# A change to a kernel

A Trainium2 kernel in raw Bass. Each change is traced through the code before it is run; then its result is given, and at the end why.

## The inputs

From the reference program:

~~~python
kernel_name = 'mk_vit_tower_d1_tok_img1024_r4_0c5a11'
~~~

The reference program's inputs, by name, type and shape:

~~~text
x: float32 [16, 3, 96, 96]
L0_tok_weight: float32 [256, 768]
L0_tok_class_token: float32 [1, 1, 256]
L0_tok_pos_embedding: float32 [1, 1, 256]
L0_attn_Wqkv: float32 [256, 768]
L0_attn_Wout: float32 [256, 256]
L0_attn_bout: float32 [256]
L0_ffn_w_q: float32 [256, 512]
L0_ffn_w_k: float32 [256, 512]
L0_ffn_w_gate: float32 [256, 64]
L0_ffn_value_experts: float32 [8, 8, 256, 64]
L0_ffn_output_experts: float32 [8, 8, 64, 256]
~~~

## The kernel

This version passes the check below. Parts that the changes do not touch are left out, as marked.

~~~python
from contextlib import ExitStack
import numpy as np
import concourse.bass as bass
from concourse import mybir
from concourse.alu_op_type import AluOpType as ALU
ACT = mybir.ActivationFunctionType
AX = mybir.AxisListType.X
F32 = mybir.dt.float32
F32R = mybir.dt.float32r
BF16 = mybir.dt.bfloat16
U8 = mybir.dt.uint8
P = 128
B, CH, IMG, PATCH = 16, 3, 96, 16
# ... lines 14 to 19 stand in the diff
DC = DIN // P
T = B * S
GI = 3
G = -(-B // GI)
R = GI * S
RL = -(-R // 16) * 16
# ... lines 26 to 31 stand in the diff
JP = 4
RT = 2
JS = JP // RT
BI = 4
NB = B // BI
UN = KC * BI
NH2, DH2, NE = 8, 64, 8
C2 = NH2 // 2
QR = DH2 + S
# ... lines 41 to 45 left out
TI = [range(t * P // S, (min((t + 1) * P, T) - 1) // S + 1) for t in range(NT)]
TI_MAX = max(len(i) for i in TI)
# ... lines 48 to 53 left out
for _n, _k in (("ident", 128), ("cos", S), ("sin", S), ("par", 4 + JS), ("keep", S), ("cbias", S),
# ... lines 55 to 58 left out
def shape_constants():
# ... lines 60 to 64 left out
    i = ((r % DH1) // 2).astype(np.float32)
    theta = np.power(np.float32(10000.0), np.float32(-2.0) * (i - np.float32(1.0)) / np.float32(DH1))
# ... lines 67 to 69 left out
    scale2 = DH2 ** -0.5
    put("par", np.stack([(r // DH1) % 2 == 0, (r // DH1) % 2 == 1, (r < DH2) * scale2, (r >= DH2) * scale2]
                    + [r // 32 % JS == j for j in range(JS)], 1))
    k2 = np.arange(S)
    key = r % DH2
    put("keep", ((key < S)[:, None] & (key[:, None] <= k2[None, :])).astype(np.float32))
    put("cbias", np.where((k2[None, :] > (r % DH2)[:, None]) & (r % DH2 < S)[:, None], -BIG, 0.0).astype(np.float32))
    put("blk2", ((key < S)[:, None] & ((r // DH2)[:, None] == np.arange(32)[None, :] // DH1)).astype(np.float32))
# ... lines 78 to 92 left out
def vit_block(nc, x, tokw, vecs, consts, wqkv, wout, w2, ve, oe, mask_rows, out):
    with ExitStack() as ctx:
        def sem(name):
            return ctx.enter_context(nc.semaphore(name))
        def sbuf(stack, name, shape, dt=F32, side="left"):
            return stack.enter_context(nc.sbuf_tensor(name, shape, dt, side=side))
        cst = sbuf(ctx, "cst", [P, NCONST])
        ident_bf = sbuf(ctx, "ident_bf", [P, P], BF16)
        gate_sel = sbuf(ctx, "gate_sel", [NH2 * NE, NH2, DH2], F32R)
        ones = sbuf(ctx, "ones", [P, P])
        half_neg = sbuf(ctx, "half_neg", [P, GI])
        h = sbuf(ctx, "h", [R, G, D])
        W2C = 2 * NH2 * DH2 + NH2 * NE
        w2s = ExitStack()
        w2hi = sbuf(w2s, "w2hi", [P, KC, W2C], F32R, "right")
        w2lo = sbuf(w2s, "w2lo", [P, KC, W2C], F32R, "right")
        NVR = 2
        veraw = sbuf(ctx, "veraw", [P, NVR, KC, NH2 * DH2])
        vehi = sbuf(ctx, "vehi", [P, NVR, KC, NH2 * DH2], F32R)
        velo = sbuf(ctx, "velo", [P, NVR, KC, NH2 * DH2], F32R)
        stat6 = sbuf(ctx, "stat6", [R, 2, 6])
        mv = sbuf(ctx, "mv", [R, 2, G, 2])
        lnv = sbuf(ctx, "lnv", [R, 2, G])
        rstd = sbuf(ctx, "rstd", [R, 2, G])
        xhat = sbuf(ctx, "xhat", [R, 2, D])
        first = ExitStack()
# ... lines 119 to 130 stand in the diff
        NQB = 3
        qb = sbuf(tok, "qb", [R, NQB, DIN], BF16)
        NQT = 4
        qT = sbuf(tok, "qT", [P, NQT, DC, R + 1], BF16)
# ... lines 135 to 137 left out
        wqraw = sbuf(tok, "wqraw", [P, NW, KC, D])
# ... lines 139 to 141 left out
        msq = sbuf(tok, "msq", [R, G])
        rrms = sbuf(tok, "rrms", [R, G])
        amc = sbuf(tok, "amc", [R, G])
        iam = sbuf(tok, "iam", [R, G])
# ... lines 146 to 160 stand in the diff
        ed = sbuf(soft, "ed", [QR, RT, KC, BI, JS, S], F32, "right")
        rden = sbuf(soft, "rden", [P, UN * S], F32, "right")
        yT = sbuf(soft, "yT", [P, KC, TP], F32, "right")
        soft.close()
        first.close()
        last = ctx
        v2 = sbuf(last, "v2", [P, NT, NH2, DH2])
        x2hi = sbuf(ctx, "x2hi", [P, KC, TP], F32R)
        x2lo = sbuf(ctx, "x2lo", [P, KC, TP], F32R)
        h1T = sbuf(last, "h1T", [P, KC, TP])
        ez = sbuf(last, "ez", [P, NT, NH2 * NE])
# ... lines 172 to 181 left out
        sc = sbuf(last, "sc", [QR, 2, C2 * GI, S])
        pe2 = sbuf(last, "pe2", [QR, 2, C2 * GI, S])
        mx2 = sbuf(last, "mx2", [QR, 2, C2 * GI])
        sm2 = sbuf(last, "sm2", [QR, 2, C2 * GI])
        rs2 = sbuf(last, "rs2", [QR, 2, C2 * GI])
        prob = sbuf(last, "prob", [QR, C2, T])
        ptb = sbuf(last, "ptb", [P, NT, NH2, TI_MAX, S])
        yo = sbuf(last, "yo", [P, KC, 2, HALF])
        qk = ExitStack()
        q2 = sbuf(qk, "q2", [P, C2, T])
        k2 = sbuf(qk, "k2", [P, C2, T])
        qk.close()
        NOR, NOE = 4, 2
        def oe_units(name, n, dt):
            return [sbuf(last, f"{name}{u}", [P, OEU, D], dt) for u in n]
        late = range(NOE, NOR)
        oeraw, oehi, oelo = oe_units("oeraw", [1], F32), oe_units("oehi", late, F32R), oe_units("oelo", late, F32R)
# ... lines 199 to 203 left out
        w2s.close()
        NGR = 3
        ot = sbuf(last, "ot", [P, T], F32, "right")
        oT = sbuf(last, "oT", [P, 2, 2, T], F32R, "right")
        gx = sbuf(last, "gx", [P, NGR, 2, 2, HALF], F32R, "right")
        ps = ctx.enter_context(nc.psum_tensor("ps", [P, 8, 512], F32))
# ... lines 210 to 212 left out
        ve_in = [sem(f"ve_in{e}") for e in range(NVR)]
        oe_in = [sem(f"oe_in{e}") for e in range(NOR)]
        mask_out = sem("mask_out")
        mask_in = [sem(f"mask_in{w}") for w in range(NMR)]
# ... lines 217 to 223 stand in the diff
            v2_ready oT_hi oThi_ready oTlo_ready g_ready main_ps oehi_ready oelo_ready acc_done out_ready qchain lnchain""".split()
        sm = {n: sem(n) for n in names}
        def cols(name, rows=P):
            a, b = _C[name]
            return cst[0:rows, a:b]
        def images(g):
            return min(GI, B - g * GI)
        def split3(pe, o, lhi, llo, rhi, rlo, start, stop):
            pe.matmul(o, llo, rhi, start=start, stop=False)
            pe.matmul(o, lhi, rlo, start=False, stop=False)
            return pe.matmul(o, lhi, rhi, start=False, stop=stop)
        NVI = 4
        NV = B // NVI
        def qk_set(hf, c):
            return [("qk", hf, c, kind) for kind in range(2)]
# ... lines 239 to 247 stand in the diff
            return RSTEPS * (len([j for j in PJ[:n] if j[0] == "qk"]) // 2) + 2
        QK2 = [(hf, c, kind) for hf in range(2) for c in range(C2) for kind in "kq"]
        PV_AT = 1
        PVB = [4 + 2 * ((c - 1) % 2) for c in range(C2)]
        NOP = (NB - 1) * BI * S // R
# ... lines 253 to 268 left out
        TILE_G = [TI[t][-1] // GI for t in range(NT)]
# ... lines 270 to 275 left out
        START = [("turn", 0), ("turn", 1), ("total", 0), ("bias", 0), ("turn", 2), ("embed", 0), ("turn", 3), ("embed", 1),
                 ("turn", 4), ("embed", 2), ("turn", 5), ("x", 0), ("embed", 3), ("x", 1), ("embed", 4), ("x", 2),
                 ("embed", 5), ("x", 3), ("job", 0), ("x", 4), ("job", 1), ("x", 5), ("job", 2), ("job", 3)]
        NSTART = len([w for w in START if w[0] == "job"])
        block = ctx.enter_context(nc.Block())
        @block.sync
        def _(sp):
# ... lines 283 to 295 left out
            sp.dma_start(w2raw[:], w2).then_inc(w2_in, 16)
# ... lines 297 to 309 left out
            def mask_load(w):
# ... lines 311 to 313 left out
                for p_ in range(2):
                    r0 = (2 * c + p_) * NE + e
                    sp.dma_start(maskb[p_ * DH2:(p_ + 1) * DH2, w % NMR],
                                 bcast(mask_rows[r0:r0 + MEU], 0, DH2)).then_inc(mask_in[w % NMR], 16)
# ... lines 318 to 339 left out
                for hf in range(2):
                    sp.wait_ge(sm["out_ready"], 2 * m + hf + 1)
                    sp.dma_start(out[m, :, hf], yo[:, m, hf]).then_inc(out_done, 16)
# ... lines 343 to 353 stand in the diff
                                   ALU.subtract).then_inc(sm["wqlo_ready"], 1)
            for g in range(G):
                pool.wait_ge(sm["sq_done"], g + 1)
                s_ = slice(g, g + 1)
# ... lines 358 to 363 stand in the diff
                pool.wait_ge(sm["w2hi_ready"], n + 1)
                part = slice(n % 2 * W2C // 2, (n % 2 + 1) * W2C // 2)
                pool.tensor_tensor(w2lo[:, n // 2, part], w2raw[:, n // 2, part], w2hi[:, n // 2, part].bitcast(F32),
                                   ALU.subtract).then_inc(sm["w2lo_ready"], 1)
# ... lines 368 to 373 left out
            for g in range(G - 1):
                if g < NW:
                    pool.wait_ge(sm["xhat_ready"], g + 1)
# ... lines 377 to 386 stand in the diff
            pool.wait_ge(sm["en_ready"], 2 * 2)
            w2_lo(0)
            pool.wait_ge(sm["en_ready"], 2 * 3)
# ... lines 390 to 393 left out
            def ve_lo(e):
# ... lines 395 to 397 left out
                pool.tensor_tensor(velo[:, e % NVR], veraw[:, e % NVR], vehi[:, e % NVR].bitcast(F32),
                                   ALU.subtract).then_inc(sm["velo_ready"], 1)
            for g in range(GI):
                rstd_of(1, g)
            pool.wait_ge(sm["x2lo_ready"], GI)
            ve_lo(0)
            for g in range(GI, G):
# ... lines 405 to 407 left out
            def less_max(g):
                k, n = g % 2, C2 * images(g)
                pool.wait_ge(sm["sc_ready"], g + 1)
                pool.tensor_tensor(sc[:, k, 0:n], sc[:, k, 0:n], bcast(mx2[:, k, 0:n], 2, S),
                                   ALU.subtract).then_inc(sm["sub_ready"], 1)
            def probabilities(g):
                k, ni = g % 2, images(g)
                n = C2 * ni
                pool.wait_ge(sm["rs_ready"], g + 1)
                pool.tensor_tensor(prob[:, :, g * R:g * R + ni * S].rearrange("p c (i s) -> p c i s", s=S),
                                   pe2[:, k, 0:n].rearrange("p (c i) s -> p c i s", c=C2),
                                   bcast(rs2[:, k, 0:n].rearrange("p (c i) -> p c i", c=C2), 3, S),
                                   ALU.mult).then_inc(sm["p2_ready"], 1)
            def oe_lo(u):
                pool.wait_ge(sm["oehi_ready"], u + 1)
                pool.tensor_tensor(oelo[u % NOR][:], oeraw[RAW[u]][:], oehi[u % NOR][:].bitcast(F32),
                                   ALU.subtract).then_inc(sm["oelo_ready"], 1)
            for n in range(NJ):
# ... lines 426 to 433 left out
                if n >= LAST:
                    e, t, h0, h1 = JOBS[n]
                    m, hs = TROWS[t], slice(h0, h1)
                    pool.wait_ge(sm["sel_ready"], n - NT + 1)
                    pool.tensor_tensor(v2[0:m, t, hs], v2[0:m, t, hs], bcast(gtop[0:m, t, hs], 2, DH2),
                                       ALU.mult).then_inc(sm["v2_ready"], 1)
        @block.scalar
        def _(act):
# ... lines 442 to 447 left out
            def round_up(g):
                act.wait_ge(sm["qpar"], g + 1)
                act.activation(xp[0:R, g], xp[0:R, g], ACT.Copy, bias=ROUND,
                               scale=qsc[:, g:g + 1]).then_inc(sm["yround_ready"], 1)
            def quantised_T(g):
                act.wait_ge(sm["qT_ps"], g + 1)
                if g >= NQT:
                    act.wait_ge(sm["proj_ps"], g - NQT + 1)
                src = ps[:, g % 2, :].bitcast(BF16)[:, 0:DC * (R + 1)].rearrange("p (c t) -> p c t", c=DC)
# ... lines 457 to 464 stand in the diff
                act.activation(wqhi[:, b], wqraw[:, b], ACT.Copy).then_inc(sm["wqhi_ready"], 1)
            def w2_hi(n):
                part = slice(n % 2 * W2C // 2, (n % 2 + 1) * W2C // 2)
                act.wait_ge(w2_in, 16)
                act.activation(w2hi[:, n // 2, part], w2raw[:, n // 2, part], ACT.Copy).then_inc(sm["w2hi_ready"], 1)
            def proj_read(n):
                what, a, c, kind = PJ[n]
                act.wait_ge(sm["proj1_ps"], n + 1)
                if what == "qk":
# ... lines 474 to 480 stand in the diff
                else:
                    if a == 0:
                        act.wait_ge(sm["vblk_zero"], 1)
                    for ii in range(2):
                        src = ps[DH2 * ii:DH2 * ii + S, PJB[n], :].rearrange("p (i a x) -> p i a x", a=2, x=P)
                        for p_ in range(2):
                            dst = vblk[DH2 * p_:DH2 * p_ + S, NVI * a + ii:NVI * (a + 1):2, :, p_]
                            ins = act.activation(dst, src[:, :, p_].rearrange("p i (h d) -> p i h d", d=DH1), ACT.Copy)
                ins.then_inc(sm["act_read"], 1)
            def bias_rows():
                act.wait_ge(sm["bias_ps"], 1)
                act.activation(biasb[:], ps[0:R, 7, :].rearrange("p (a d) -> p a d", a=2),
                               ACT.Copy).then_inc(sm["bias_sb"], 1)
# ... lines 494 to 503 left out
            act.activation(tern[:], tw[:], ACT.Copy, bias=-ROUND).then_inc(sm["tern_ready"], 1)
# ... lines 505 to 515 left out
            quantised_T(5)
            x1_hi(0)
            wq_hi(2)
            x1_hi(1)
# ... lines 520 to 530 stand in the diff
                if kind == 1 and b >= 1:
                    act.wait_ge(sm["den_ps"], b)
                for t in range(2):
                    act.wait_ge(sm["s_ps"], 4 * b + 2 * kind + t + 1)
                    src = ps[0:QR, 2 * t:2 * t + 2, 0:KC * 2 * JS * S]
                    if kind == 0:
                        dst = en[:, b % 2, t].rearrange("p r c i j s -> p r (c i j s)")
                    else:
# ... lines 539 to 561 stand in the diff
                    act.wait_ge(sm["ve_ps"], NT * (e - NVR + 1))
                act.activation(vehi[:, e % NVR], veraw[:, e % NVR], ACT.Copy).then_inc(sm["vehi_ready"], 1)
# ... lines 564 to 570 stand in the diff
            def x2_hi(g):
                act.wait_ge(sm["x2T_ps"], g + 1)
                src = ps[:, 2 + g % 2, 0:2 * KC * R].rearrange("p (a c t) -> p a c t", a=2, c=KC)
                act.activation(h1T[:, :, g * R:(g + 1) * R], src[:, 1], ACT.Copy)
                act.activation(x2hi[:, :, g * R:(g + 1) * R], src[:, 0], ACT.Copy).then_inc(sm["x2hi_ready"], 1)
            def exp_gate(t):
                act.wait_ge(sm["gate_ps"], t + 1)
                act.activation(ez[0:TROWS[t], t], ps[0:TROWS[t], t % 2, 0:NH2 * NE], ACT.Exp,
                               scale=-1.0).then_inc(sm["ez_ready"], 1)
            def qk2_evac(n):
                hf, c, kind = QK2[n]
                act.wait_ge(sm["qk2_ps"], n + 1)
                src, col = ps[:, 4 + n % 4, 0:HALF], slice(hf * HALF, (hf + 1) * HALF)
                if kind == "k":
                    act.activation(k2[:, c, col], src, ACT.Copy).then_inc(sm["qk2_ready"], 1)
                else:
                    act.activation(q2[:, c, col], src, ACT.Copy, scale=DH2 ** -0.5).then_inc(sm["qk2_ready"], 1)
            for kind, n in D_ORDER:
                if kind == "turn":
                    x2_hi(n)
                elif kind == "gate":
                    exp_gate(n)
                elif kind == "qk":
                    qk2_evac(n)
            def first_expert(g):
                act.wait_ge(sm["ve_ps"], g + 1)
                act.activation(v2[0:TROWS[g], g].rearrange("p a b -> p (a b)"), ps[0:TROWS[g], 4 + g % 4, :],
                               ACT.Copy).then_inc(sm["sel0_ready"], 1)
            def exp2(g):
# ... lines 600 to 602 left out
                n = C2 * images(g)
                act.activation(pe2[:, g % 2, 0:n], sc[:, g % 2, 0:n], ACT.Exp).then_inc(sm["e2_ready"], 1)
            def gmT_evac(g):
                act.wait_ge(sm["gmT_ps"], g + 1)
                act.activation(gmThi[:, g * P:g * P + TROWS[g]], ps[0:NH2 * NE, g % 2, 0:TROWS[g]],
                               ACT.Copy).then_inc(sm["gmThi_ready"], 1)
            def spread_p(t):
                m = TROWS[t]
                act.wait_ge(sm["pt_ps"], t + 1)
                src = ps[0:m, t % 2, :].rearrange("p (h s) -> p h s", h=NH2)[:, :, 0:S]
                for j in range(len(TI[t])):
                    ins = act.activation(ptb[0:m, t, :, j], src, ACT.Copy,
                                         scale=cols("blk", m)[:, t * TI_MAX + j:t * TI_MAX + j + 1])
                ins.then_inc(sm["ptb_ready"], 1)
            def oe_hi(u):
# ... lines 618 to 620 left out
                act.activation(oehi[u % NOR][:], oeraw[RAW[u]][:], ACT.Copy).then_inc(sm["oehi_ready"], 1)
# ... lines 622 to 625 left out
            for n in range(2 * C2):
                c, hf = n // 2, n % 2
                act.wait_ge(sm["gateb_ps"], n + 1)
                act.activation(gateb[:, c, hf * HALF:(hf + 1) * HALF], ps[:, hf, 0:HALF],
                               ACT.Copy).then_inc(sm["gateb_ready"], 1)
# ... lines 631 to 639 left out
            def oT_hi(c):
# ... lines 641 to 643 left out
                act.activation(oT[:, c % 2, 0], ot[:], ACT.Copy).then_inc(sm["oThi_ready"], 1)
# ... lines 645 to 649 left out
        def _(dve):
# ... lines 651 to 659 left out
            def quant_scales(groups):
                def each(op):
                    for g in groups:
                        op(slice(g, g + 1)).then_inc(sm["qchain"], 1)
# ... lines 664 to 667 left out
                each(lambda s_: dve.tensor_scalar(amc[:, s_], amax[:, s_], rrms[:, s_], Q_EPS, ALU.mult, ALU.max))
                each(lambda s_: dve.reciprocal(iam[:, s_], amc[:, s_]))
                for g in groups:
                    s_ = slice(g, g + 1)
                    dve.scalar_tensor_tensor(out=qsc[:, s_], in0=rrms[:, s_], scalar=127.0, in1=iam[:, s_],
                                             op0=ALU.mult, op1=ALU.mult).then_inc(sm["qpar"], 1)
            def quantised(g):
# ... lines 675 to 677 left out
                dve.tensor_scalar(qb[:, g % NQB], xp[0:R, g], ROUND, 127.0, ALU.subtract,
# ... lines 679 to 684 left out
            def ln_apply(which, g):
# ... lines 686 to 689 left out
                dve.tensor_scalar(xhat[:, g % 2], h[:, g], mv[:, which, g, 0:1], rstd[:, which, g:g + 1],
                                  ALU.subtract, ALU.mult).then_inc(sm["xhat_ready"], 1)
            def embed(g):
# ... lines 693 to 695 left out
                    dve.wait_ge(sm["dqs_ready"], 1)
                step("h0_ready", dve.scalar_tensor_tensor(
                    out=h[:, g], in0=ps[0:R, 2 + g % 2, 0:D], scalar=dqs[:, g:g + 1], in1=biasb[:, 0],
                    op0=ALU.mult, op1=ALU.add))
# ... lines 700 to 708 stand in the diff
            quant_scales([0])
            absmax(1)
            quantised(0)
            quant_scales([1])
# ... lines 713 to 716 left out
            step("wscale", dve.tensor_scalar(small[:, 1:2], ps[:, 6, 0:1], 1.0 / (D * DIN), Q_EPS, ALU.mult, ALU.max))
            step("wscale", dve.reciprocal(small[:, 2:3], small[:, 1:2]))
            step("clip_t", dve.tensor_scalar(tw[:], tw[:], small[:, 2:3], 1.0, ALU.mult, ALU.min))
# ... lines 720 to 725 left out
            step("wscale", dve.tensor_scalar(small[:, 3:4], small[:, 1:2], 1.0 / 127.0, None, ALU.mult))
# ... lines 727 to 729 left out
            dve.tensor_scalar(dqs[:], amc[:], small[0:R, 3:4], None, ALU.mult).then_inc(sm["dqs_ready"], 1)
# ... lines 731 to 749 left out
            x1_lo(4)
            x1_lo(5)
            def rope(r):
# ... lines 753 to 785 stand in the diff
                if b:
                    dve.wait_ge(sm["yT_ready"], b)
                dve.wait_ge(sm["den_ps"], b + 1)
                dve.reciprocal(rden[:], ps[:, 5 + 2 * (b % 2), 0:UN * S]).then_inc(sm["rden_ready"], 1)
            def normalise(b):
                dve.wait_ge(sm["rden_ready"], b + 1)
                dve.wait_ge(sm["pv_ps"], b + 1)
                dve.tensor_tensor(yT[:, :, b * BI * S:(b + 1) * BI * S],
                                  ps[:, 4 + 2 * (b % 2), 0:UN * S].rearrange("p (c t) -> p c t", c=KC),
                                  rden[:].rearrange("p (c t) -> p c t", c=KC), ALU.mult).then_inc(sm["yT_ready"], 1)
# ... lines 796 to 808 left out
            def x2_lo(g):
                dve.wait_ge(sm["x2hi_ready"], g + 1)
                tc = slice(g * R, (g + 1) * R)
                dve.tensor_tensor(x2lo[:, :, tc], ps[:, 2 + g % 2, 0:KC * R].rearrange("p (c t) -> p c t", c=KC),
                                  x2hi[:, :, tc].bitcast(F32), ALU.subtract).then_inc(sm["x2lo_ready"], 1)
# ... lines 814 to 833 left out
            def gates(tiles):
                m, n, w = TROWS[tiles[0]], len(tiles), slice(tiles[0], tiles[-1] + 1)
# ... lines 836 to 839 left out
                top, first = gtop[0:m, w].rearrange("p t h -> p (t h)"), grk[0:m, 0:n].rearrange("p t h -> p (t h)")
# ... lines 841 to 844 left out
                step("gchain", dve.tensor_tensor(eq, eq, bcast(cols("rank", m), 1, n * NH2), ALU.mult))
                step("gchain", dve.tensor_reduce(first, eq, AX, ALU.max))
                step("gchain", dve.tensor_tensor(hot, eq, bcast(first, 2, NE), ALU.is_equal))
                dve.tensor_tensor(heads(gm[0:m, w]), hot, gt, ALU.mult).then_inc(sm["gm_ready"], 1)
            def row_max(g):
                k, n = g % 2, C2 * images(g)
# ... lines 851 to 853 left out
                for p_ in range(2):
                    rows = slice(DH2 * p_, DH2 * p_ + S)
                    src = ps[rows, 2 + p_, 0:n * S].rearrange("p (u s) -> p u s", s=S)
                    step("schain", dve.tensor_tensor(sc[rows, k, 0:n], src, bcast(cols("cbias")[rows], 1, n), ALU.add))
                dve.tensor_reduce(mx2[:, k, 0:n], sc[:, k, 0:n], AX, ALU.max).then_inc(sm["sc_ready"], 1)
            def row_sum(g):
                k, n = g % 2, C2 * images(g)
# ... lines 861 to 865 left out
            def gate_halves(t):
                dve.wait_ge(sm["gmThi_ready"], t + 1)
                tc, m = slice(t * P, t * P + TROWS[t]), TROWS[t]
                dve.tensor_tensor(gmTlo[:, tc], ps[0:NH2 * NE, t % 2, 0:m], gmThi[:, tc].bitcast(F32),
                                  ALU.subtract).then_inc(sm["gmTlo_ready"], 1)
                dve.tensor_scalar(maskT[:, tc], gmThi[:, tc].bitcast(F32), 0.0, None,
                                  ALU.is_gt).then_inc(sm["maskT_ready"], 1)
            def select(n):
# ... lines 874 to 880 left out
                dve.copy_predicated(v2[0:m, t, h0:h1], bcast(onehot[0:m, t, h0:h1, e], 2, DH2),
                                    ps[0:m, JBANK[n], 0:(h1 - h0) * DH2].rearrange("p (a b) -> p a b", b=DH2)).then_inc(
                    sm["sel_ready"], 1)
            def first_chunk(hf):
                col = slice(hf * HALF, (hf + 1) * HALF)
# ... lines 886 to 891 left out
                dve.tensor_tensor(gx[:, 0, 0, hf], maskb[:, 0, 0, col], oT[:, 0, 0, col].bitcast(F32),
                                  ALU.mult).then_inc(sm["g_ready"], 1)
                step("oT_hi", dve.tensor_tensor(oT[:, 0, 1, col], ot[:, col], oT[:, 0, 0, col].bitcast(F32), ALU.subtract))
                dve.tensor_tensor(gx[:, 0, 1, hf], maskb[:, 0, 0, col], oT[:, 0, 1, col].bitcast(F32),
                                  ALU.mult).then_inc(sm["glo_ready" if hf else "g0_ready"], 1)
# ... lines 897 to 909 left out
            def oe_lo(u):
# ... lines 911 to 913 left out
                dve.tensor_tensor(oelo[u % NOR][:], oeraw[RAW[u]][:], oehi[u % NOR][:].bitcast(F32),
                                  ALU.subtract).then_inc(sm["oelo_ready"], 1)
            def by_half(a):
                return a.rearrange("p (a t) -> p a t", a=2)
            for k in range(1, C2 * NE):
                c, w = k // NE, k // MEU
                if k % NE == PV_AT + 3 and c + 1 < C2:
                    o = PVB[c + 1]
                    dve.wait_ge(sm["pv2_ps"], c + 1)
                    dve.tensor_tensor(by_half(ot[:]), ps[:, o:o + 2, 0:HALF], by_half(gateb[:, c + 1]),
                                      ALU.mult).then_inc(sm["ot_ready"], 1)
                if k % NE == PV_AT + 5 and c + 1 < C2:
                    dve.wait_ge(sm["oThi_ready"], c + 1)
                    dve.tensor_tensor(oT[:, (c + 1) % 2, 1], ot[:], oT[:, (c + 1) % 2, 0].bitcast(F32),
                                      ALU.subtract).then_inc(sm["oTlo_ready"], 1)
# ... lines 929 to 936 left out
                dve.tensor_tensor(gx[:, k % NGR].rearrange("p a b t -> p a (b t)"),
                                  bcast(maskb[:, w % NMR, k % MEU], 1, 2), oT[:, c % 2].bitcast(F32),
                                  ALU.mult).then_inc(sm["glo_ready"], 1)
            for m in range(KC):
                for hf in range(2):
                    dve.wait_ge(sm["acc_done"], 2 * m + hf + 1)
                    dve.tensor_tensor(yo[:, m, hf], ps[:, 2 * m + hf, 0:HALF], h1T[:, m, hf * HALF:(hf + 1) * HALF],
                                      ALU.add).then_inc(sm["out_ready"], 1)
        @block.tensor
        def _(pe):
            def bias_job():
                pe.wait_ge(const_in, 16)
                pe.wait_ge(vec_in, 16)
                for a in range(2):
                    ins = pe.matmul(ps[0:R, 7, a * D:(a + 1) * D], cols("rowsel", 3)[:, a * R:(a + 1) * R], vrow[:],
                                    start=True, stop=True)
                ins.then_inc(sm["bias_ps"], 1)
            def total_job():
                pe.wait_ge(sm["pool_setup"], 2)
                pe.wait_ge(sm["wabs"], 1)
                pe.matmul(ps[:, 6, 0:1], ones[:], small[:, 0:1], start=True, stop=True).then_inc(sm["tot_ps"], 1)
            def qT_there(g):
                pe.wait_ge(sm["qT2_sb"], g + 1)
# ... lines 960 to 980 left out
            def turn_x(g):
                pe.wait_ge(sm["xhat_ready"], g + 1)
                if g >= 2:
                    pe.wait_ge(sm["x1lo_ready"], g - 1)
# ... lines 985 to 988 left out
            def bank_free(m):
                pe.wait_ge(sm["act_read"], act_reads(m))
                if PJ[m][0] == "qk":
                    pe.wait_ge(sm["rope_t"], rope_reads(m))
            def proj_job(n):
                what, a, c, kind = PJ[n]
                pe.wait_ge(sm["x1lo_ready"], GI if n < NEARLY else G)
                pe.wait_ge(sm["wqlo_ready"], kind + 1 if what == "qk" else NW)
                if PJPREV[n] >= 0:
                    bank_free(PJPREV[n])
                elif PJB[n] >= 6:
                    pe.wait_ge(sm["bias_sb"], 1)
                elif PJB[n] >= 4:
                    pe.wait_ge(sm["x1lo_ready"], G)
                elif PJB[n] >= 2:
                    pe.wait_ge(sm["h0_ready"], G)
                else:
# ... lines 1006 to 1021 stand in the diff
            for what, n in START:
                if what == "turn":
                    turn_q(n)
                elif what == "total":
                    total_job()
                elif what == "bias":
                    bias_job()
                elif what == "embed":
                    embed(n)
                elif what == "x":
# ... lines 1032 to 1049 stand in the diff
                    for ii in range(2):
                        i = b * BI + 2 * t + ii
                        for c in range(KC):
                            o = (c * 2 + ii) * JS * S
                            for r in range(RT):
                                rows = slice(r * P // RT, (r + 1) * P // RT)
                                key = (kun if kind else krot)[rows, c, i]
                                qry = (qun if kind else qrot)[rows, c, i].rearrange("p a b -> p (a b)")
                                ins = pe.matmul(ps[0:QR, 2 * t + r, o:o + JS * S], key, qry, start=True, stop=True)
# ... lines 1059 to 1066 stand in the diff
                    if ii % 2 == 0:
                        pe.wait_ge(sm["en_ready"], 2 * b + ii // 2 + 1)
                    if b == NB - 1 and ii == 2:
                        turn_x2(0)
                    for c in range(KC):
                        u = c * BI + ii
                        for j in range(JP):
                            vv = vblk[:, b * BI + ii, c * JP + j].rearrange("p a b -> p (a b)")
                            ins = pe.matmul(ps[32 * j:32 * j + 32, 4 + 2 * (b % 2), u * S:(u + 1) * S], vv,
                                            en[:, b % 2, ii // 2, j // JS, c, ii % 2, j % JS], start=True, stop=True)
                ins.then_inc(sm["pv_ps"], 1)
# ... lines 1078 to 1085 stand in the diff
                    ins = pe.matmul(ps[32 * j:32 * j + 32, 5 + 2 * (b % 2), 0:UN * S], cols("blk2", QR),
                                    ed[:, j // JS, :, :, j % JS], start=True, stop=True)
                ins.then_inc(sm["den_ps"], 1)
            def out_proj(g):
# ... lines 1090 to 1096 left out
                for k in range(KC):
                    ins = pe.matmul(ps[0:R, o, w:w + D], yT[:, k, g * R:(g + 1) * R], wo[:, k],
                                    start=(k == 0), stop=(k == KC - 1))
                ins.then_inc(sm["op_ps"], 1)
            def turn_x2(g):
# ... lines 1102 to 1106 left out
                for a in range(2):
                    for c in range(KC):
                        src = (h[:, g] if a else xhat[:, g % 2])[:, c * P:(c + 1) * P]
                        o = (a * KC + c) * R
                        ins = pe.transpose(ps[:, 2 + g % 2, o:o + R], src, cst[0:R, 0:R])
# ... lines 1112 to 1118 stand in the diff
                    out_proj(0)
                    out_proj(1)
                    denominators(b)
                    for g in range(2, NOP):
                        out_proj(g)
                attend(b)
            NQ = NH2 * DH2
            def gate_job(t):
                if t == 1:
                    pe.wait_ge(sm["h1_ready"], G)
                elif t >= 2:
                    pe.wait_ge(sm["ez_ready"], t - 1)
                pe.wait_ge(sm["x2lo_ready"], groups_of(t))
                tc = slice(t * P, t * P + TROWS[t])
                for k in range(KC):
                    ins = split3(pe, ps[0:TROWS[t], t % 2, 0:NH2 * NE], x2hi[:, k, tc], x2lo[:, k, tc],
                                 w2hi[:, k, 2 * NQ:], w2lo[:, k, 2 * NQ:], k == 0, k == KC - 1)
                ins.then_inc(sm["gate_ps"], 1)
            def qk2_job(n):
                hf, c, kind = QK2[n]
                if n == 0:
                    pe.wait_ge(sm["h1_ready"], 2)
                elif n == 1:
                    pe.wait_ge(sm["h1_ready"], NOP)
                elif n < 4:
# ... lines 1144 to 1146 left out
                base = (NQ if kind == "k" else 0) + c * P
                tc = slice(hf * HALF, (hf + 1) * HALF)
                pe.wait_ge(sm["x2lo_ready"], 3 if hf == 0 else G)
                for k in range(KC):
                    ins = split3(pe, ps[:, 4 + n % 4, 0:HALF], w2hi[:, k, base:base + P], w2lo[:, k, base:base + P],
                                 x2hi[:, k, tc], x2lo[:, k, tc], k == 0, k == KC - 1)
                ins.then_inc(sm["qk2_ps"], 1)
            pe.wait_ge(sm["w2lo_ready"], 4)
            for kind, n in D_ORDER:
                if kind == "turn":
                    if n:
                        turn_x2(n)
                elif kind == "gate":
                    gate_job(n)
                elif kind == "out":
# ... lines 1162 to 1164 left out
            def value_job(n):
# ... lines 1166 to 1169 left out
                elif before < NT:
# ... lines 1171 to 1175 left out
                tc, f = slice(t * P, t * P + TROWS[t]), slice(h0 * DH2, h1 * DH2)
                for k in range(KC):
                    ins = split3(pe, ps[0:TROWS[t], JBANK[n], 0:(h1 - h0) * DH2], x2hi[:, k, tc], x2lo[:, k, tc],
# ... lines 1179 to 1189 left out
            def gate_rows(n):
                c, hf = n // 2, n % 2
                if n < 2:
                    pe.wait_ge(sm["gmTlo_ready"], NT)
                    pe.wait_ge(sm["pool_setup"], 3)
                else:
                    pe.wait_ge(sm["gateb_ready"], n - 1)
                rows, col = gate_sel[:, 2 * c:2 * c + 2].rearrange("p a b -> p (a b)"), slice(hf * HALF, (hf + 1) * HALF)
                pe.matmul(ps[:, hf, 0:HALF], rows, gmTlo[:, col], start=True, stop=False)
                pe.matmul(ps[:, hf, 0:HALF], rows, gmThi[:, col], start=False, stop=True).then_inc(sm["gateb_ps"], 1)
            def scores2(g):
# ... lines 1201 to 1205 left out
                ni = images(g)
# ... lines 1207 to 1227 left out
            def attend2(c, t, o):
                m, runs = TROWS[t], []
                for i in TI[t]:
                    kind = (i // (B // 2), t > 0 and i in TI[t - 1], t + 1 < NT and i in TI[t + 1])
# ... lines 1232 to 1253 left out
            def product(k, m, hf):
                u = k // OEU
                col = slice(m * P, (m + 1) * P)
                return split3(pe, ps[:, 2 * m + hf, 0:HALF], oehi[u % NOR][:, k % OEU, col], oelo[u % NOR][:, k % OEU, col],
                              gx[:, k % NGR, 0, hf], gx[:, k % NGR, 1, hf], k == 0, k == C2 * NE - 1)
            def first_product(hf):
# ... lines 1260 to 1265 left out
                for m in range(KC):
                    o, col = operands(m)
# ... lines 1268 to 1270 left out
                for m in range(KC):
                    o, col = operands(m)
# ... lines 1273 to 1345 left out
~~~

## The check

Each version is built for the chip and then run in the instruction-level simulator with its race detector on. The run must end, and the outputs must be finite and agree with the reference within bounds. A version can fail by a data race, a semaphore race, a deadlock, NaN or inf, wrong values, a read of memory that it has not written, or a refusal by the build. The simulator fills memory that was never written with NaN and refuses most reads of bytes that still belong to an earlier tile.

## Change 1, to the kernel above

~~~diff
--- before.py
+++ after.py
@@ -14,6 +14,7 @@
 SIDE = IMG // PATCH
 NPATCH = SIDE * SIDE
 S = NPATCH + 1
+SE = S + S % 2
 D = 256
 KC = D // P
 DIN = PATCH * PATCH * CH
@@ -26,6 +27,7 @@
 TP = G * R
 NT = -(-T // P)
 HALF = T // 2
+QH = B // 2 * SE
 NH1, DH1 = 16, 16
 NW = 3
 PAIRS = NH1 // 2
@@ -119,12 +121,14 @@
         proj = ExitStack()
         wqhi = sbuf(proj, "wqhi", [P, NW, KC, D], F32R, "right")
         wqlo = sbuf(proj, "wqlo", [P, NW, KC, D], F32R, "right")
-        x1hi = sbuf(proj, "x1hi", [P, KC, TP], F32R, "right")
-        x1lo = sbuf(proj, "x1lo", [P, KC, TP], F32R, "right")
-        x1hi2 = sbuf(proj, "x1hi2", [P, KC, B, DH2], F32R, "right")
-        x1lo2 = sbuf(proj, "x1lo2", [P, KC, B, DH2], F32R, "right")
+        x1hi = sbuf(proj, "x1hi", [P, KC, B, DH2], F32R, "right")
+        x1lo = sbuf(proj, "x1lo", [P, KC, B, DH2], F32R, "right")
         wo = sbuf(first, "wo", [P, KC, D])
         biasb = sbuf(first, "biasb", [R, 2, D])
+        kun = sbuf(first, "kun", [P, KC, B, QR])
+        krot = sbuf(first, "krot", [P, KC, B, QR])
+        w2raw = sbuf(first, "w2raw", [P, KC, W2C])
+        vblk = sbuf(first, "vblk", [QR, B, PAIRS, 2, DH1])
         tok = ExitStack()
         xp = sbuf(tok, "xp", [RL, G, DIN])
         sqjunk = sbuf(tok, "sqjunk", [R, 2, DIN])
@@ -146,15 +150,11 @@
         qsc = sbuf(tok, "qsc", [R, G])
         dqs = sbuf(tok, "dqs", [R, G])
         tok.close()
-        ropet = sbuf(first, "ropet", [P, 2, 2, HALF])
-        ropex = sbuf(first, "ropex", [P, 2, HALF])
-        partner = sbuf(first, "partner", [P, 2, HALF])
+        ropet = sbuf(first, "ropet", [P, 2, 2, QH])
+        ropex = sbuf(first, "ropex", [P, 2, QH])
+        partner = sbuf(first, "partner", [P, 2, QH])
         qun = sbuf(first, "qun", [P, KC, B, JS, S])
-        kun = sbuf(first, "kun", [P, KC, B, QR])
         qrot = sbuf(first, "qrot", [P, KC, B, JS, S])
-        krot = sbuf(first, "krot", [P, KC, B, QR])
-        vblk = sbuf(first, "vblk", [QR, B, PAIRS, 2, DH1])
-        w2raw = sbuf(first, "w2raw", [P, KC, W2C])
         proj.close()
         soft = ExitStack()
         en = sbuf(soft, "en", [QR, 2, 2, RT, KC, 2, JS, S], F32, "right")
@@ -217,7 +217,7 @@
         out_done = sem("out_done")
         names = """pool_setup ident_ready bias_ps bias_sb wabs tot_ps wscale clip_t tern_pre tern_ready sq_done msq_ready rrms_ready
             qpar dqs_ready amaxed yround_ready qb_ready qT_ps proj_ps h0_ready lnv_ready rstd_ready xhat_ready x1T_ps x1hi_ready
-            x1lo_ready x1_apart apart_zero keys_zero vblk_zero wqhi_ready wqlo_ready w2hi_ready w2lo_ready act_read rope_t krot_ready proj1_ps qT2_sb
+            x1lo_ready apart_zero keys_zero vblk_zero wqhi_ready wqlo_ready w2hi_ready w2lo_ready act_read rope_t proj1_ps qT2_sb
             s_ps exp_ready en_ready pv_ps den_ps rden_ready yT_ready yT_pad op_ps h0b_ready h1_ready x2T_ps x2hi_ready
             x2lo_ready qk2_ps qk2_ready gate_ps ez_ready gchain gm_ready gmT_ps gmThi_ready gmTlo_ready maskT_ready gateb_ps gateb_ready
             s2_ps sc_ready sub_ready e2_ready schain sc_zero rs_ready p2_ready pt_ps pv0_ps g0_ready pv2_ps ot_ready glo_ready ptb_ready vehi_ready velo_ready ve_ps sel0_ready sel_ready
@@ -239,9 +239,9 @@
         PJ = qk_set(0, 0) + qk_set(0, 1) + [("v", m, 0, 0) for m in range(NV // 2)] + qk_set(1, 0)
         PJ += [("v", m, 0, 0) for m in range(NV // 2, NV)] + qk_set(1, 1)
         NPJ, NEARLY = len(PJ), KC * 2
-        PJB = [0, 1] + [2, 3] + [4, 5] + [6, 7] + [0, 1] + [4, 5]
+        PJB = [0, 1] + [2, 3] + [4, 5] + [6, 7] + [4, 5] + [6, 7]
         PJPREV = [max([m for m in range(n) if PJB[m] == PJB[n]], default=-1) for n in range(NPJ)]
-        RSTEPS = 6
+        RSTEPS = 8
         def act_reads(n):
             return n + 1
         def rope_reads(n):
@@ -343,11 +343,10 @@
             sp.wait_ge(out_done, 16 * 2 * KC)
         @block.gpsimd
         def _(pool):
-            pool.memset(ones[:], 1.0).then_inc(sm["pool_setup"], 1)
             pool.memset(half_neg[:], -0.5).then_inc(sm["pool_setup"], 1)
-            for apart in (x1hi2, x1lo2):
-                pool.memset(apart[:, :, :, S:].bitcast(F32), 0.0).then_inc(sm["apart_zero"], 1)
-            pool.wait_ge(sm["pool_setup"], 2)
+            pool.memset(vblk[:].rearrange("p i h a b -> p (i h a b)"), 0.0).then_inc(sm["vblk_zero"], 1)
+            pool.memset(kun[:, :, :, S:DH2], 0.0).then_inc(sm["keys_zero"], 1)
+            pool.wait_ge(sm["pool_setup"], 1)
             def qkv_lo(b):
                 pool.wait_ge(sm["wqhi_ready"], b + 1)
                 pool.tensor_tensor(wqlo[:, b], wqraw[:, b], wqhi[:, b].bitcast(F32),
@@ -358,6 +357,12 @@
                 pool.tensor_scalar(msq[:, s_], ssq[:, s_], 1.0 / DIN, 1e-6, ALU.mult, ALU.add).then_inc(sm["msq_ready"], 1)
                 pool.wait_ge(sm["msq_ready"], g + 1)
                 pool.tensor_tensor(rrms[:, s_], msq[:, s_], half_neg[0:R, 0:1], ALU.pow).then_inc(sm["rrms_ready"], 1)
+                if g == 0:
+                    pool.memset(krot[:, :, :, S:DH2], 0.0).then_inc(sm["keys_zero"], 1)
+                    pool.memset(ones[:], 1.0).then_inc(sm["pool_setup"], 1)
+                elif g == 1:
+                    for apart in (x1hi, x1lo):
+                        pool.memset(apart[:, :, :, S:].bitcast(F32), 0.0).then_inc(sm["apart_zero"], 1)
             pool.wait_ge(const_in, 16)
             pool.tensor_copy(gate_sel[:], bcast(cols("hsel", NH2 * NE), 2, DH2)).then_inc(sm["pool_setup"], 1)
             def w2_lo(n):
@@ -377,10 +382,6 @@
                     qkv_lo(g)
                 if g + 2 < G:
                     rstd_of(0, g + 2)
-            pool.wait_ge(sm["wqlo_ready"], NW)
-            pool.memset(vblk[:].rearrange("p i h a b -> p (i h a b)"), 0.0).then_inc(sm["vblk_zero"], 1)
-            for keys in (kun, krot):
-                pool.memset(keys[:, :, :, S:DH2], 0.0).then_inc(sm["keys_zero"], 1)
             pool.wait_ge(sm["x1lo_ready"], G)
             for g in range(G):
                 pool.tensor_tensor(h[:, g], h[:, g], biasb[:, 1], ALU.add).then_inc(sm["h0b_ready"], 1)
@@ -457,8 +458,9 @@
                 act.activation(qT[:, g % NQT, :, 0:R], src[:, :, 0:R], ACT.Copy).then_inc(sm["qT2_sb"], 1)
             def x1_hi(g):
                 act.wait_ge(sm["x1T_ps"], g + 1)
-                act.activation(x1hi[:, :, g * R:(g + 1) * R],
-                               ps[:, 4 + g % 2, 0:KC * R].rearrange("p (c t) -> p c t", c=KC),
+                n = images(g)
+                act.activation(x1hi[:, :, g * GI:g * GI + n, 0:S],
+                               ps[:, 4 + g % 2, 0:KC * R].rearrange("p (c i s) -> p c i s", c=KC, s=S)[:, :, 0:n],
                                ACT.Copy).then_inc(sm["x1hi_ready"], 1)
             def wq_hi(b):
                 act.wait_ge(wqkv_in, 16)
@@ -474,7 +476,7 @@
                     if n == 0:
                         act.wait_ge(sm["qb_ready"], G)
                     im = slice(a * B // 2, (a + 1) * B // 2)
-                    src = ps[:, PJB[n], 0:HALF].rearrange("p (i s) -> p i s", s=S)
+                    src = ps[:, PJB[n], 0:QH].rearrange("p (i s) -> p i s", s=SE)[:, :, 0:S]
                     for j in range(2):
                         dst = kun[:, c, im, DH2 * j:DH2 * j + S] if kind else qun[:, c, im, j]
                         ins = act.activation(dst, src, ACT.Copy, scale=cols("par")[:, (0 if kind else 4) + j:][:, 0:1])
@@ -520,11 +522,6 @@
             for g in range(2, G):
                 x1_hi(g)
                 w2_hi(g - 2)
-            def x1_apart(hf):
-                tc, im = slice(hf * HALF, (hf + 1) * HALF), slice(hf * B // 2, (hf + 1) * B // 2)
-                for once, apart in ((x1hi, x1hi2), (x1lo, x1lo2)):
-                    src = once[:, :, tc].bitcast(F32).rearrange("p c (i s) -> p c i s", s=S)
-                    act.activation(apart[:, :, im, 0:S], src, ACT.Copy).then_inc(sm["x1_apart"], 1)
             def exps(b, kind):
                 if kind == 0 and b >= 2:
                     act.wait_ge(sm["pv_ps"], b - 1)
@@ -539,23 +536,8 @@
                         src = src.rearrange("p r (c x) -> p r c x", c=KC)
                         dst = ed[:, :, :, 2 * t:2 * t + 2].rearrange("p r c i j s -> p r c (i j s)")
                     act.activation(dst, src, ACT.Exp, scale=DH1 ** -0.5).then_inc(sm["exp_ready"], 1)
-            def keys_turned(r):
-                hf, c = r // KC, r % KC
-                act.wait_ge(sm["keys_zero"], 2)
-                act.wait_ge(sm["rope_t"], RSTEPS * r + 4)
-                src = ropet[:, r % 2, 1].rearrange("p (i s) -> p i s", s=S)
-                for j in range(2):
-                    ins = act.activation(krot[:, c, hf * B // 2:(hf + 1) * B // 2, DH2 * j:DH2 * j + S], src, ACT.Copy,
-                                         scale=cols("par")[:, j:j + 1])
-                ins.then_inc(sm["krot_ready"], 1)
-            for n in range(NPJ):
+            for n in range(NPJ - 2):
                 proj_read(n)
-                if n == 2:
-                    x1_apart(0)
-                elif n == 4:
-                    x1_apart(1)
-                elif n in (5, 7, 9):
-                    keys_turned((n - 5) // 2)
             def ve_hi(e):
                 act.wait_ge(ve_in[e % NVR], 16 * (e // NVR + 1))
                 if e >= NVR:
@@ -564,7 +546,8 @@
             for b in range(NB):
                 exps(b, 0)
                 if b == 0:
-                    keys_turned(3)
+                    proj_read(NPJ - 2)
+                    proj_read(NPJ - 1)
                 exps(b, 1)
                 if b < NVR:
                     ve_hi(b)
@@ -700,9 +683,10 @@
                 ln_stats(0, g)
             def x1_lo(g):
                 dve.wait_ge(sm["x1hi_ready"], g + 1)
-                tc = slice(g * R, (g + 1) * R)
-                dve.tensor_tensor(x1lo[:, :, tc], ps[:, 4 + g % 2, 0:KC * R].rearrange("p (c t) -> p c t", c=KC),
-                                  x1hi[:, :, tc].bitcast(F32), ALU.subtract).then_inc(sm["x1lo_ready"], 1)
+                n = images(g)
+                hi, lo = (x[:, :, g * GI:g * GI + n, 0:S] for x in (x1hi, x1lo))
+                dve.tensor_tensor(lo, ps[:, 4 + g % 2, 0:KC * R].rearrange("p (c i s) -> p c i s", c=KC, s=S)[:, :, 0:n],
+                                  hi.bitcast(F32), ALU.subtract).then_inc(sm["x1lo_ready"], 1)
             absmax(0)
             dve.wait_ge(ident_in, 16)
             dve.tensor_copy(ident_bf[:], cols("ident")).then_inc(sm["ident_ready"], 1)
@@ -753,33 +737,36 @@
                 hf, c = r // KC, r % KC
                 im = slice(hf * B // 2, (hf + 1) * B // 2)
                 def by_image(a):
-                    return a.rearrange("p k (i s) -> p k i s", s=S)
+                    return a.rearrange("p k (i s) -> p k i s", s=SE)[:, :, :, 0:S]
                 def many(ins):
                     ins.then_inc(sm["rope_t"], 1)
                     count["rope_t"] = count.get("rope_t", 0) + 1
                 cos, sin = (bcast(bcast(cols(t), 1, B // 2), 1, 2) for t in ("cos", "sin"))
                 n = PJ.index(("qk", hf, c, 0))
-                own = ps[:, PJB[n]:PJB[n] + 2, 0:HALF]
+                own = ps[:, PJB[n]:PJB[n] + 2, 0:QH]
                 tmp, part = by_image(ropet[:, r % 2]), by_image(ropex[:])
                 dve.wait_ge(sm["act_read"], act_reads(n + 1))
-                if r >= 2:
-                    dve.wait_ge(sm["krot_ready"], r - 1)
                 many(dve.stream_shuffle(partner[:], own, [i ^ 1 for i in range(32)]))
                 step("rope_t", dve.tensor_tensor(tmp, by_image(own), cos, ALU.mult))
                 step("rope_t", dve.tensor_tensor(part, by_image(partner[:]), sin, ALU.mult))
                 step("rope_t", dve.tensor_tensor(tmp, tmp, part, ALU.add))
                 for j in range(2):
-                    many(dve.tensor_scalar(qrot[:, c, im, j], ropet[:, r % 2, 0].rearrange("p (i s) -> p i s", s=S),
-                                           cols("par")[:, 4 + j:5 + j], None, ALU.mult))
+                    many(dve.tensor_scalar(qrot[:, c, im, j], tmp[:, 0], cols("par")[:, 4 + j:5 + j], None, ALU.mult))
+                for j in range(2):
+                    many(dve.tensor_scalar(krot[:, c, im, DH2 * j:DH2 * j + S], tmp[:, 1], cols("par")[:, j:j + 1],
+                                           None, ALU.mult))
             def causal(b):
                 for t in range(2):
                     dve.wait_ge(sm["exp_ready"], 4 * b + t + 1)
                     v = en[:, b % 2, t].rearrange("p r c i j s -> p (r c i j) s")
                     dve.tensor_tensor(v, v, bcast(cols("keep", QR), 1, 2 * KC * JP),
                                       ALU.mult).then_inc(sm["en_ready"], 1)
-            for r in range(2 * KC):
-                rope(r)
+            rope(0)
+            dve.wait_ge(sm["keys_zero"], 2)
+            rope(1)
+            rope(2)
             causal(0)
+            rope(3)
             dve.wait_ge(sm["proj1_ps"], NPJ)
             dve.memset(yT[:, :, T:TP], 0.0).then_inc(sm["yT_pad"], 1)
             def denominators(b):
@@ -1006,16 +993,16 @@
                     qT_there(G - 1)
                 if what == "qk":
                     for k in range(KC):
-                        wb, tc, col = kind, slice(a * HALF, (a + 1) * HALF), slice(c * P, (c + 1) * P)
-                        ins = split3(pe, ps[:, PJB[n], 0:HALF], wqhi[:, wb, k, col], wqlo[:, wb, k, col],
-                                     x1hi[:, k, tc], x1lo[:, k, tc], k == 0, k == KC - 1)
+                        wb, im, col = kind, slice(a * B // 2, (a + 1) * B // 2), slice(c * P, (c + 1) * P)
+                        ins = split3(pe, ps[:, PJB[n], 0:QH].rearrange("p (i s) -> p i s", s=SE),
+                                     wqhi[:, wb, k, col], wqlo[:, wb, k, col],
+                                     x1hi[:, k, im, 0:SE], x1lo[:, k, im, 0:SE], k == 0, k == KC - 1)
                 else:
                     pe.wait_ge(sm["apart_zero"], 2)
-                    pe.wait_ge(sm["x1_apart"], 2 * (a * NVI * 2 // B + 1))
                     for ii in range(NVI // 2):
                         i = NVI * a + 2 * ii
                         for k in range(KC):
-                            xh, xl = (x[:, k, i:i + 2].rearrange("p i s -> p (i s)")[:, 0:QR] for x in (x1hi2, x1lo2))
+                            xh, xl = (x[:, k, i:i + 2].rearrange("p i s -> p (i s)")[:, 0:QR] for x in (x1hi, x1lo))
                             ins = split3(pe, ps[0:QR, PJB[n], ii * D:(ii + 1) * D], xh, xl,
                                          wqhi[:, NW - 1, k], wqlo[:, NW - 1, k], k == 0, k == KC - 1)
                 ins.then_inc(sm["proj1_ps"], 1)
@@ -1032,18 +1019,15 @@
                     turn_x(n)
                 else:
                     proj_job(n)
-            for n in range(NSTART, NPJ):
+            for n in range(NSTART, NPJ - 2):
                 proj_job(n)
             def scores(b, kind):
                 late = b * BI * 2 // B + 1
                 pe.wait_ge(sm["keys_zero"], 2)
                 pe.wait_ge(sm["rope_t"], RSTEPS * KC * late)
-                pe.wait_ge(sm["krot_ready"], KC * late)
                 pe.wait_ge(sm["act_read"], act_reads(PJ.index(("qk", late - 1, KC - 1, 1))))
                 if b == kind == 0:
-                    for n in range(NPJ):
-                        if PJB[n] < 4 and n not in PJPREV:
-                            bank_free(n)
+                    bank_free(NEARLY - 1)
                 for t in range(2):
                     if b + kind:
                         pe.wait_ge(sm["exp_ready"], 4 * b + 2 * kind + t - 1)
@@ -1059,8 +1043,7 @@
                     ins.then_inc(sm["s_ps"], 1)
             def attend(b):
                 if b < 2:
-                    pe.wait_ge(sm["act_read"], act_reads(NPJ - 1))
-                    pe.wait_ge(sm["rope_t"], rope_reads(NPJ - 1))
+                    bank_free(NPJ - 3 if b == 0 else NPJ - 1)
                 if b >= 2:
                     pe.wait_ge(sm["yT_ready"], b - 1)
                 for ii in range(BI):
@@ -1078,8 +1061,7 @@
             def denominators(b):
                 pe.wait_ge(sm["exp_ready"], 4 * b + 4)
                 if b < 2:
-                    pe.wait_ge(sm["act_read"], act_reads(NPJ - 1))
-                    pe.wait_ge(sm["rope_t"], rope_reads(NPJ - 1))
+                    bank_free(NPJ - 3 if b == 0 else NPJ - 1)
                 if b >= 2:
                     pe.wait_ge(sm["yT_ready"], b - 1)
                 for j in range(JP):
@@ -1112,7 +1094,10 @@
                 ins.then_inc(sm["x2T_ps"], 1)
             for b in range(NB):
                 scores(b, 0)
-                if b:
+                if b == 0:
+                    proj_job(NPJ - 2)
+                    proj_job(NPJ - 1)
+                else:
                     denominators(b - 1)
                 scores(b, 1)
                 if b == NB - 1:
~~~

### Trace

1. The hunks, in the order of the diff.
- Constants: SE = 38 (S = 37), and QH = 8·38 = 304.
- SBUF: x1hi/x1lo become [P,2,16,64] and x1hi2/x1lo2 go. kun, krot, w2raw and vblk move to before `tok`. ropet, ropex and partner widen to QH.
- Semaphores x1_apart and krot_ready go. PJB's last pairs become banks 4,5 and 6,7. RSTEPS is 8.
- Pool: the memsets are reordered.
- - ACT: x1_hi writes per image, proj_read slices QH columns and reads S of each image's SE, x1_apart and keys_turned go, and the last two proj_reads move between exps(0,0) and exps(0,1).
- DVE: x1_lo goes per image, rope writes krot itself, and causal(0) comes before rope(3).
- PE: the qk matmul reads SE columns per image, proj jobs 10 and 11 move after scores(0,0), and the bank waits change.

2. Shapes. QH = 304 fp32 is 1216 bytes, inside one 2 KiB bank. The moving operand `x1hi[:, k, im, 0:SE]` is 8×38 and the output is viewed as 8×38, so they agree. For g = 5, images(5) = 1, and x1_hi writes only image 15. The half-0 jobs wait `x1lo_ready` for 3 groups, images 0..8, which covers images 0..7.

3. Column 37 of each image is new to the qk matmul. Who writes it? `pool.memset(apart[:, :, :, S:]...)` at g == 1. The qk branch has no `apart_zero` wait. It does wait `wqlo_ready` at kind+1, and Pool issues qkv_lo in the later loop. The Trainium skill states that each Q7 runs strict FIFO and an instruction completes only when all eight cores have finished it, so a completed qkv_lo(0) implies that both earlier memsets have completed on every core. This closes through `wqlo_ready`.

4. pool_setup: half_neg makes 1, ones (g == 0) makes 2, gate_sel makes 3. `total_job` waits 2 and gate_rows waits 3, so the counts still name the right writes. Could total_job deadlock? PE first does turns 0 and 1, which need the quantisation of groups 0 and 1. Pool issues ones after rrms(0) and needs nothing from total_job to get there.

5. Early memsets of kun, krot and vblk: these buffers used to stand after `tok.close()`, kun and krot over the token buffers. They are now allocated before `tok`, so the early writes hit no live tile. ACT writes kun at 0..36 and 64..100, and the memset covers 37..63, so they are disjoint. The move adds 12928 + 12928 + 8704 + 16384 = 50944 bytes beneath tok; the right side drops by 10656. Several sizes are left out, so no full total can be formed.

6. rope: one shuffle, three steps, two qrot and two krot writes give 8 increments, matching RSTEPS. PSUM `own` is read by the first two, matching the `+ 2` in rope_reads. scores for half 0 waits 8·2·1 = 16, after both chunks' krot. The removed krot_ready waits have no reader left, because DVE now does those writes, covered by rope_t; `keys_zero` is still waited on by scores.

7. PSUM banks. Jobs 10 and 11 take banks 6 and 7, whose previous owners are 6 and 7. bank_free(6) waits act_read 7 and rope_t 8·2+2 = 18. scores(0,0) uses banks 0..3; bank_free(3) waits act_read 4 and rope_t 10. attend(0) writes bank 4 and denominators(0) bank 5, after bank_free(9). attend(1) uses bank 6 after bank_free(11). These hold.

8. SBUF under the moved jobs. The right side after w2hi/w2lo holds, in proj: wqhi (3·2·256·4 = 6144 bytes), wqlo (6144), x1hi (8192), x1lo (8192). `proj.close()` precedes `soft`, whose first tile is `en`, of 2·2·2·2·2·2·37·4 = 9472 bytes. So en begins where wqhi began. Do proj's tiles still have a reader when en is first written? Before the change PE issued all 12 jobs before any score, so s_ps implied that they were done. Now PE runs scores(0,0), then `proj_job(NPJ - 2)` and `proj_job(NPJ - 1)`, which read `wqhi[:, wb, k, col]` and `wqlo[:, wb, k, col]` for wb = 0 and 1.

9. The writer is ACT exps(0,0). Its waits are: `pv_ps` only for b >= 2; `den_ps` only for kind 1; then `act.wait_ge(sm["s_ps"], 4 * b + 2 * kind + t + 1)`, that is, 1 and 2. After s_ps 1 it writes `en[:, 0, 0]`. Nothing in it waits on proj1_ps. The proj_reads that do wait for proj1_ps 11 and 12 follow exps(0,0) in ACT's order.

10. Do the bytes meet? Counting upwards from the shared base, en[:,0] is bytes 0..4735; wqhi[:,0] and [:,1] are 0..4095: overlap. Counting downwards from the top, en[:,0] lies at −9472..−4736; wqhi[:,0] at −6144..−4096 and wqlo[:,1] at −10240..−8192: overlap as well. Partitions 0..100 are common. Either way, job 10 or 11 reads bytes that ACT's Exp writes.

11. Does some chain order them the other way, read before write? PE reaches job 10 only after issuing the matmuls that raise s_ps to 2, and ACT may start at s_ps 1. PE's bank_free(6) asks only for act_read 7 and rope_t 18, neither of which is tied to exp_ready. So ACT's write and PE's read are unordered, and whichever part comes late would read exponentials as weights. DVE's causal(0) also rewrites en[:,0] before rope(3), after exp_ready 1 and 2, again with no proj1_ps wait. The `dve.wait_ge(sm["proj1_ps"], NPJ)` guards only later writes, from the yT memset on.

12. Remaining places. rden and yT lie over x1 and are written after that wait on proj1_ps. ed is written by exps(0,1), after proj_read(11), which has waited for proj1_ps 12. No cycle appears: job 10 needs rope(2), which precedes causal(0) on DVE.

13. Weighing: only one fault survives, the unordered sharing between en and wqhi/wqlo. It arises on every schedule as an unordered pair, so the race detector should report it before wrong values reach an output. The forecast is a data race between ACT's first Exp writes into en (or DVE's causal) and PE's reads of the query/key weights in jobs 10 and 11.

Verdict before the run: it fails with a data race (chance of passing: 7 in 100).

### Result

The version read memory that it had not written, or went out of bounds.

~~~text
RuntimeError: Attempt to read data for sbuf tensor wqhi (id: 22) accessed memory that's potentially conflicting with
  - en (line 100, 
~~~

## Trying a fix

Steps 8 to 11 found this fault: the message's wqhi (id: 22) is what the moved jobs read, and its en, cut after "line 100", is what `exps(0, 0)` writes. The repair gives en bytes outside proj; placing it left after qrot keeps the overlap that a wait would remove.

~~~diff
--- before.py
+++ after.py
@@ -156,7 +156,7 @@
         qun = sbuf(first, "qun", [P, KC, B, JS, S])
         qrot = sbuf(first, "qrot", [P, KC, B, JS, S])
+        en = sbuf(first, "en", [QR, 2, 2, RT, KC, 2, JS, S])
         proj.close()
         soft = ExitStack()
-        en = sbuf(soft, "en", [QR, 2, 2, RT, KC, 2, JS, S], F32, "right")
         ed = sbuf(soft, "ed", [QR, RT, KC, BI, JS, S], F32, "right")
         rden = sbuf(soft, "rden", [P, UN * S], F32, "right")
~~~

With en, the left tiles after `tok.close()` take 38144 bytes; the printed large tok tiles alone take 40704, so the peak should not grow. The token readers precede `s_ps`. The shifted ed, rden and yT are still written after jobs 10 and 11. Later left tiles now cover en; the printed q2, k2 and ptb writes follow attend(3). Left-out early writes are the main risk, so a pass is likely. Chance of passing: 80 in 100.

The patched version passed the check.

The run confirms that `en` outside proj's bytes is enough for the check; the patched version was not run on a chip. It cures the fault and gives up nothing of the change: `exps(0, 0)` may still overlap jobs 10 and 11. That `q2`, `k2` or `ptb` cover `en` rests on left-out tile sizes, and that every token reader precedes `s_ps` rests partly on left-out lines, so the forecast guessed there. Another place to mend (not run) is `exps`, with a `proj1_ps` wait, at the cost of that overlap.

## Why change 1 failed

The check's own rule decides: most reads of bytes that belong to another tile are refused, and the matmul's read of wqhi is one of them. Before the change, `for n in range(NSTART, NPJ)` ran ahead of `scores`, so every projection job preceded the first `s_ps`. ACT's loop `for n in range(NPJ)` also waited for `proj1_ps` 12 ahead of `exps(0, 0)`. Either order alone protected the weights, and the change removed both for jobs 10 and 11.

A chip could be harmed (not run): ACT's writes and PE's reads are ordered by nothing, and the Trainium skill's overview calls unsynchronised concurrent access to one memory a real hazard. PE could multiply exponentials as weights.

The trace in hindsight. Steps 8 to 11 found the true pair and the missing order. The false step is 13: "the race detector should report it before wrong values reach an output". It assumed that an unordered pair is always named a race, and did not set it against the check's other rule, a refusal of a read of bytes that belong to another tile.

The printed code showed that the refusal could come first. The two accesses go through different names, `en` and `wqhi`, over shared bytes. PE reaches the moved jobs only after issuing all of `scores(0, 0)`, and job 10 also waits at `bank_free(6)`. ACT can start at `s_ps` 1, so a write to `en` before the last weight read was the likely order, and such a read is refused at once.

The recounts of steps 5, 6, 7 and 10 hold: 50944 and 10656 bytes, 8 increments, `rope_t` 18 and 10, and the overlaps in both directions. The patched version passed, so the check met no second fault behind this one.

To carry over. When a job is moved past the first write of a tile that reuses its operands' bytes, check that some chain of waits still orders the write after that job's reads, or give the tile other bytes. If the write can land first, the simulator may refuse the read before any race is reported.
